# A change to a kernel

A Trainium2 kernel in raw Bass. Each change is traced through the code before it is run; then its result is given, and at the end why.

## The inputs

From the reference program:

~~~python
kernel_name = 'mk_vit_tower_d1_tok_img1024_r4_a5fa00'
~~~

The reference program's inputs, by name, type and shape:

~~~text
x: float32 [32, 3, 96, 96]
L0_tok_W: float32 [256, 768]
L0_tok_b: float32 [256]
L0_tok_pos_embd: float32 [1, 36, 256]
L0_attn_wq: float32 [1024, 256]
L0_attn_wk: float32 [256, 256]
L0_attn_wv: float32 [256, 256]
L0_attn_wo: float32 [256, 1024]
L0_attn_q_norm_w: float32 [64]
L0_attn_k_norm_w: float32 [64]
L0_ffn_w_q: float32 [256, 2048]
L0_ffn_bn_gamma: float32 [2048]
L0_ffn_bn_beta: float32 [2048]
L0_ffn_keys: float32 [8, 64, 2, 128]
L0_ffn_down_embed: float32 [4096, 256]
L0_ffn_up_embed: float32 [4096, 256]
~~~

## The kernel

This version passes the check below. Parts that the changes do not touch are left out, as marked.

~~~python
import concourse.bass as bass
from concourse import mybir
from contextlib import ExitStack
IMAGES = 32
PATCHES = 36
TOK = IMAGES * PATCHES
DIM = 256
FC = DIM // 128
PATCH_DIM = 768
KC = PATCH_DIM // 128
HEADS, KV_HEADS, HD = 16, 4, 64
REP = HEADS // KV_HEADS
QC = HEADS * HD // 128
GIMG = 3
GT = GIMG * PATCHES
NG = -(-IMAGES // GIMG)
PAD_TOK = NG * GT
FH, KD, KEYS, TOPK = 8, 128, 64, 8
NC2 = 2 * FH
EXPERTS = KEYS * KEYS
EC = EXPERTS // 128
NT = TOK // 128
# ... lines 23 to 26 left out
HG = 4
NHG = EC // HG
# ... lines 29 to 31 left out
def vit_block(nc, x_t, tok_w, tok_b, pos, ident_in, bias_in, wq_in, wkv_in, wo_in, qw_in, kw_in,
# ... lines 33 to 39 left out
    AX = mybir.AxisListType
    ds = bass.ds
    ctx = ExitStack()
    with ctx:
        def sb(name, shape, dt, scope=ctx):
            return scope.enter_context(nc.sbuf_tensor(name, shape, dt))
        def sem(name):
            return ctx.enter_context(nc.semaphore(name))
# ... lines 48 to 52 left out
        hT = sb("hT", [128, FC, PAD_TOK], fp32)
        xnT = sb("xnT", [128, FC, TOK], fp32)
        downT = sb("downT", [128, FC, EXPERTS], fp32)
        up = sb("up", [128, EC, DIM], fp32)
        ident = sb("ident", [128, 128], fp32)
# ... lines 58 to 64 left out
        tokw = sb("tokw", [128, KC, DIM], fp32, p1)
        posb = sb("posb", [128, FC, PATCHES], fp32, p1)
        tokb = sb("tokb", [128, FC], fp32, p1)
        wq = sb("wq", [128, FC, HEADS * HD], fp32, p1)
        wkv = sb("wkv", [128, FC, 2 * KV_HEADS * HD], fp32, p1)
# ... lines 70 to 73 left out
        bias = sb("bias", [GT, KV_HEADS, REP, GT], fp32, p1)
        d1 = sb("d1", [128, FC, GT], fp32, p1)
        sq1 = sb("sq1", [128, FC, GT], fp32, p1)
        sqq = sb("sqq", [GT, HEADS + KV_HEADS, HD], fp32, p1)
        msum = sb("msum", [GT, HEADS + KV_HEADS], fp32, p1)
# ... lines 79 to 82 left out
        qT = sb("qT", [128, QC, GT], fp32, p1)
        kT = sb("kT", [128, KV_HEADS // 2, GT], fp32, p1)
        vall = sb("vall", [GT, NG, KV_HEADS * HD], fp32, p1)
        vcur = sb("vcur", [GT, KV_HEADS * HD], fp32, p1)
        sm = sb("sm", [GT, KV_HEADS, REP, GT], fp32, p1)
        nmax = sb("nmax", [GT, KV_HEADS, REP], fp32, p1)
        psums = sb("psums", [GT, HEADS], fp32, p1)
# ... lines 90 to 94 left out
        p2 = ctx
# ... lines 96 to 103 left out
        top_i = sb("top_i", [128, NT, NC2, TOPK], fp32, p2)
# ... lines 105 to 127 left out
        picksT = sb("picksT", [128, 3, 128], fp16, p2)
# ... lines 129 to 136 left out
        sims = sb("sims", [128, 2, NT, KEYS], fp32, p3)
        p3.close()
        onehot_lo = sb("onehot_lo", [128, 128, 128], fp16, p2)
# ... lines 140 to 149 stand in the diff
        const_ready, iota_ready = sem("const_ready"), sem("iota_ready")
        embedded, posb_ready, h_ready = sem("embedded"), sem("posb_ready"), sem("h_ready")
# ... lines 152 to 158 stand in the diff
        biased = [sem(f"biased{g}") for g in range(KV_HEADS)]
        max_ready = [sem(f"max_ready{g}") for g in range(KV_HEADS)]
        exp_ready, pinv_ready, pn_ready, vcur_ready = sem("exp_ready"), sem("pinv_ready"), sem("pn_ready"), sem("vcur_ready")
        pt_ready, pt_copied_act, pt_copied_dve = sem("pt_ready"), sem("pt_copied_act"), sem("pt_copied_dve")
        o_ready, o_copied_act, o_copied_dve = sem("o_ready"), sem("o_copied_act"), sem("o_copied_dve")
        wo_ready, h2_ready = sem("wo_ready"), sem("h2_ready")
# ... lines 165 to 171 left out
        zs_ready, zi_ready, gate_ready, gate16_ready, gate2_ready = (sem(n) for n in ("zs_ready", "zi_ready", "gate_ready", "gate16_ready", "gate2_ready"))
        pickab_ready, mask_ready, masked_ready, key_ready = (sem(n) for n in ("pickab_ready", "mask_ready", "masked_ready", "key_ready"))
        expert_ready, elohi_ready, lohi2_ready = (sem(n) for n in ("expert_ready", "elohi_ready", "lohi2_ready"))
# ... lines 175 to 187 stand in the diff
            sp.dma_start(downT[:], down_in).then_inc(ld_down, 16)
            sp.dma_start(up[:], up_in).then_inc(ld_up, 16)
            sp.dma_start(gamma[:], gamma_in).then_inc(ld_gamma, 16)
# ... lines 191 to 193 left out
            sp.dma_start(wqc[:, 1], ffn_wq[1]).then_inc(ld_wqc[1], 16)
            sp.dma_start(keysT[:], keys_in).then_inc(ld_keys, 16)
            with sp.Fori(1, NC2 // 2) as j:
# ... lines 197 to 207 stand in the diff
            def mean_of_group(g, first=False):
                if not first:
                    pe.wait_ge(d_ready, g)
                    pe.wait_ge(vare_ready, g)
# ... lines 212 to 275 stand in the diff
                        last = mm(ps[:, 2 * b + f, 0:n], tokw[:, k, f * 128:(f + 1) * 128], xT[:, k, t0:t0 + n],
                                  start=k == 0, stop=k == KC - 1)
                        if k == KC - 1:
# ... lines 279 to 281 left out
            pe.wait_ge(ld_ident, 16)
# ... lines 283 to 310 stand in the diff
                    last = mm(ps[:, b, 0:BLK], mean_w[:], hT[:, f, b * BLK:(b + 1) * BLK], start=f == 0, stop=f == FC - 1)
# ... lines 312 to 345 left out
                router_sim(2 * j + 1, 1)
# ... lines 347 to 366 stand in the diff
                pe.wait_ge(gated, t + 1)
                for k in range(NTG):
                    if not (first and k < 4):
                        pe.wait_ge(acts_ready, t * NTG + k - 3)
                    for n in range(TG):
                        tok = k * TG + n
                        last = mm(ps[:, 2 + k % 4, n * EC:(n + 1) * EC], onehot_lo[:, :, tok], gated_hi[:, :, tok],
                                  start=True, stop=True)
                    last.then_inc(gate_mm, 1)
            def up_product(t, first=False):
                pe.wait_ge(acts_ready, (t + 1) * NTG)
                if not first:
                    pe.wait_ge(up_copied, t)
                for c in range(EC):
                    for f in range(FC):
                        last = mm(ps[:, 6 + f, 0:128], up[:, c, f * 128:(f + 1) * 128],
                                  act_h[:, ds(t % 2, 1), c, :].rearrange("p o t -> p (o t)"), start=c == 0, stop=c == EC - 1)
                last.then_inc(up_ready, 1)
# ... lines 385 to 409 stand in the diff
            act.dma_start(posb[:], pos).then_inc(ld_pos, 16)
            act.dma_start(tokb[:], tok_b).then_inc(ld_tokb, 16)
            act.dma_start(ident[:], ident_in).then_inc(ld_ident, 16)
# ... lines 413 to 416 left out
            def square_d(g, first=False):
                act.wait_ge(d_ready, g + 1)
# ... lines 419 to 433 stand in the diff
                  scale=rinv[:, HEADS + KV_HEADS:HEADS + KV_HEADS + 1]).then_inc(v_ready, 1)
# ... lines 435 to 488 stand in the diff
                act.wait_ge(d2_ready, b + 1)
# ... lines 490 to 496 left out
            def affine(c, s, first=False):
                act.wait_ge(bnb_ready, c + 1)
                if not first:
                    act.wait_ge(sim_ready, c - 1)
                for b in range(NB):
                    last = A(qb[:, s, b * BLK:(b + 1) * BLK], ps[:, 3 * s + b, 0:BLK], ACT.Identity,
                             bias=bnb[:, s:s + 1], scale=bna[:, s:s + 1])
                last.then_inc(qb_ready, 1)
            def copy_sim(c, s, first=False):
                act.wait_ge(sim_ready, c + 1)
                if not first:
                    act.wait_ge(topi_ready, c - 1)
                A(sims[:, s, 0:8, :].rearrange("p t k -> p (t k)"), ps[:, 6, :], ACT.Copy)
                A(sims[:, s, 8, :], ps[:, 7, 0:KEYS], ACT.Copy).then_inc(sim_copied, 1)
            affine(0, 0, first=True)
            affine(1, 1, first=True)
# ... lines 513 to 530 stand in the diff
            def copy_picks(t, first=False):
# ... lines 532 to 538 stand in the diff
                    act.wait_ge(sum_ready, t)
# ... lines 540 to 562 stand in the diff
            V = nc.vector
            def centre(g, first=False):
                dve.wait_ge(mean_ready, g + 1)
                if not first:
# ... lines 567 to 618 stand in the diff
                V.tensor_tensor(hT[:, :, ds(g * GT, GT)], hT[:, :, ds(g * GT, GT)],
                                ps[:, 6, 0:FC * GT].rearrange("p (f t) -> p f t", t=GT), ALU.add).then_inc(h2_ready, 1)
# ... lines 621 to 627 left out
            for b, (t0, n) in enumerate(blocks1):
                for f in range(FC):
                    dve.wait_ge(embedded, 2 * b + f + 1)
                    V.tensor_tensor(hT[:, f, t0:t0 + n].rearrange("p (b t) -> p b t", t=PATCHES),
                                    ps[:, 2 * b + f, 0:n].rearrange("p (b t) -> p b t", t=PATCHES),
                                    spread(posb[:, f, :], 1, n // PATCHES), ALU.add).then_inc(h_ready, 1)
            dve.wait_ge(h_ready, FC * len(blocks1))
# ... lines 635 to 669 stand in the diff
            dve.wait_ge(h2_ready, NG)
# ... lines 671 to 674 left out
            for b in range(NB):
                dve.wait_ge(root_ready, b + 1)
                V.reciprocal(root[:, b % 2], root[:, b % 2]).then_inc(rroot_ready, 1)
# ... lines 678 to 684 stand in the diff
                last.then_inc(stats_ready, 1)
                dve.wait_ge(stats_ready, c + 1)
                dve.nop(nofuse=True)
# ... lines 688 to 693 stand in the diff
                V.tensor_scalar(bna[:, s:s + 1], gamma[:, ds(c, 1)], rstd[:, 0:1], None, ALU.mult).then_inc(bna_ready, 1)
                dve.wait_ge(bna_ready, c + 1)
# ... lines 696 to 702 stand in the diff
                dve.nop(nofuse=True)
# ... lines 704 to 709 stand in the diff
                    last = V.max_index(best_i[:, s, t, :], best_s[:, s, t, :], sims[:, s, t, :])
# ... lines 711 to 734 stand in the diff
                for h in range(FH):
                    last = V.max(best[:, h, :], comb[:, h].rearrange("p a b -> p (a b)"))
                last.then_inc(best_ready, 1)
                dve.wait_ge(best_ready, t + 1)
# ... lines 739 to 744 stand in the diff
                dve.wait_ge(pick_ready, t + 1)
# ... lines 746 to 779 left out
            def one_hots(t, first=False):
# ... lines 781 to 794 left out
            def gate_hidden(t):
                dve.wait_ge(gelu_ready, (t + 1) * NHG)
                for k in range(NTG):
                    dve.wait_ge(gate_mm, t * NTG + k + 1)
                    h = act_h[:, ds(t % 2, 1), :, k * TG:(k + 1) * TG].rearrange("p o c t -> p (o c) t")
                    V.scalar_tensor_tensor(h, ps[:, 2 + k % 4, :].rearrange("p (t c) -> p c t", c=EC), 1.0 / GATE_SCALE, h,
# ... lines 801 to 815 stand in the diff
            P = nc.gpsimd
            NQK = HEADS + KV_HEADS + 1
# ... lines 818 to 823 left out
            def normalise_p(g, first=False):
                pool.wait_ge(pinv_ready, g + 1)
                if not first:
                    pool.wait_ge(pt_ready, g)
                P.tensor_tensor(pn[:], sm[:].rearrange("p a b k -> p (a b) k"), spread(pinv[:], 2, GT), ALU.mult).then_inc(pn_ready, 1)
# ... lines 829 to 835 stand in the diff
            P.memset(eps_ln[:], LN_EPS)
            P.memset(hT[:, :, TOK:PAD_TOK], 0.0).then_inc(const_ready, 1)
# ... lines 838 to 851 left out
            def batch_root(c):
                pool.wait_ge(bnv_ready, c + 1)
                P.tensor_tensor(rstd[:], bnv[:], half_neg[:, 0:1], ALU.pow).then_inc(rstd_ready, 1)
            def keep_top(c, s):
                pool.wait_ge(topi_ready, c + 1)
                P.tensor_copy(top_s[:, :, ds(c, 1), :].rearrange("p t o k -> p t (o k)"), best_s[:, s])
# ... lines 858 to 881 stand in the diff
    from concourse import mybir
# ... lines 883 to 891 left out
    hidden = (k > q) | (k < q - 16) | (k // PATCHES != q // PATCHES)
# ... lines 893 to 921 left out
~~~

## The check

Each version is built for the chip and then run in the instruction-level simulator with its race detector on. The run must end, and the outputs must be finite and agree with the reference within bounds. A version can fail by a data race, a semaphore race, a deadlock, NaN or inf, wrong values, a read of memory that it has not written, or a refusal by the build. The simulator fills memory that was never written with NaN and refuses most reads of bytes that still belong to an earlier tile. The race detector takes semaphore waits and drains, with what follows from them, as order. Queue order serves between TensorE's matmuls and transposes, except in the row-tile case below; on another engine it does not order a compute instruction's write after an earlier compute instruction's read, whatever the distance. It also counts as data races, when nothing orders them, two engines on one PSUM bank and 32-partition quadrant, reads included; two matmuls from different row tiles of one tiling mode into one bank and quadrant; and two Pool instructions in which different Q7 cores both read or both write the same 16 partitions, the cores being counted from each operand's start partition. A wait on an engine's compute instruction covers its earlier compute instructions. Most reads of SBUF or PSUM bytes last written under another tensor's name are refused, padding included.

## Change 1, to the kernel above

~~~diff
--- before.py
+++ after.py
@@ -140,10 +140,12 @@
         gated_hi = sb("gated_hi", [128, EC, 128], fp16, p2)
         act_h = sb("act_h", [128, 2, EC, 128], fp32, p2)
         upout = sb("upout", [128, FC, 128], fp32, p2)
-        outs = sb("outs", [128, 2, FC, 128], fp32, p2)
+        outs = sb("outs", [128, FC, 128], fp32, p2)
         ps = ctx.enter_context(nc.psum_tensor("ps", [128, 8, 512], fp32))
+        QK_PARTS = ((1, 0, 8), (2, 8, 8), (3, 16, 4))
         ld_x = [sem(f"ld_x{k}") for k in range(KC)]
-        ld_tokw, ld_pos, ld_tokb, ld_ident, ld_bias = (sem(n) for n in ("ld_tokw", "ld_pos", "ld_tokb", "ld_ident", "ld_bias"))
+        ld_tokw = [sem(f"ld_tokw{k}") for k in range(KC)]
+        ld_pos, ld_tokb, ld_ident, ld_bias = (sem(n) for n in ("ld_pos", "ld_tokb", "ld_ident", "ld_bias"))
         ld_wq, ld_wkv, ld_wo, ld_qw, ld_kw = (sem(n) for n in ("ld_wq", "ld_wkv", "ld_wo", "ld_qw", "ld_kw"))
         ld_gamma, ld_beta, ld_keys, ld_down, ld_up = (sem(n) for n in ("ld_gamma", "ld_beta", "ld_keys", "ld_down", "ld_up"))
         ld_wqc = [sem(f"ld_wqc{s}") for s in range(2)]
@@ -152,7 +154,8 @@
         kscale_ready = sem("kscale_ready")
         mean_ready, d_ready, sq_ready, var_ready = sem("mean_ready"), sem("d_ready"), sem("sq_ready"), sem("var_ready")
         q0_ready, q1_ready, kv_ready = sem("q0_ready"), sem("q1_ready"), sem("kv_ready")
-        sqq_ready, msum_ready, vare_ready = sem("sqq_ready"), sem("msum_ready"), sem("vare_ready")
+        sqq_ready = [sem(f"sqq_ready{n}") for n in range(3)]
+        msum_ready, vare_ready = sem("msum_ready"), sem("vare_ready")
         rmsv_ready, rinv_ready, v_ready, qkn_ready = sem("rmsv_ready"), sem("rinv_ready"), sem("v_ready"), sem("qkn_ready")
         qkt_ready, qkt_copied = sem("qkt_ready"), sem("qkt_copied")
         score_ready = [sem(f"score_ready{g}") for g in range(KV_HEADS)]
@@ -175,13 +178,13 @@
         picks_tr, picks_copied, lot_ready, lo_hot, hi_hot, gated = (sem(n) for n in ("picks_tr", "picks_copied", "lot_ready", "lo_hot", "hi_hot", "gated"))
         down_ready, gelu_ready, gate_mm, acts_ready = (sem(n) for n in ("down_ready", "gelu_ready", "gate_mm", "acts_ready"))
         up_ready, up_copied, sum_ready = sem("up_ready"), sem("up_copied"), sem("sum_ready")
-        stored = [sem(f"stored{s}") for s in range(2)]
+        stored = sem("stored")
         block = ctx.enter_context(nc.Block())
         blocks1 = [(0, 432), (432, 432), (864, 288)]
         @block.sync
         def _(sp):
-            sp.dma_start(tokw[:], tok_w).then_inc(ld_tokw, 16)
             for k in range(KC):
+                sp.dma_start(tokw[:, k, :], tok_w[:, k, :]).then_inc(ld_tokw[k], 16)
                 sp.dma_start(xT[:, k, :], x_t[k]).then_inc(ld_x[k], 16)
             sp.dma_start(bias[:], bias_in).then_inc(ld_bias, 16)
             sp.dma_start(wo[:], wo_in).then_inc(ld_wo, 16)
@@ -197,11 +200,10 @@
                 for s in range(2):
                     sp.wait_ge(fq_ready, 2 * j + s - 1)
                     sp.dma_start(wqc[:, s], ffn_wq[ds(2 * j + s, 1)].rearrange("o p f n -> p (o f) n")).then_inc(ld_wqc[s], 16)
-            for t in range(NT):
+            with sp.Fori(0, NT) as t:
                 sp.wait_ge(sum_ready, t + 1)
-                sp.dma_start(out[:, :, t * 128:(t + 1) * 128], outs[:, t % 2]).then_inc(stored[t % 2], 16)
-            sp.wait_ge(stored[0], 16 * ((NT + 1) // 2))
-            sp.wait_ge(stored[1], 16 * (NT // 2))
+                sp.dma_start(out[:, :, ds(t * 128, 128)], outs[:]).then_inc(stored, 16)
+            sp.wait_ge(stored, 16 * NT)
         @block.tensor
         def _(pe):
             mm = nc.tensor.matmul
@@ -212,64 +214,70 @@
                 for f in range(FC):
                     last = mm(ps[:, 0, 0:GT], mean_w[:], hT[:, f, ds(g * GT, GT)], start=f == 0, stop=f == FC - 1)
                 last.then_inc(mean_ready, 1)
-            def project_group(g, first=False):
+            def variance_of_group(g):
                 pe.wait_ge(sq_ready, g + 1)
                 for f in range(FC):
                     last = mm(ps[0:GT, 0, 256:257], sq1[:, f, :], mean_w[:, 0:1], start=f == 0, stop=f == FC - 1)
                 last.then_inc(var_ready, 1)
-                if not first:
-                    pe.wait_ge(qkt_copied, g)
-                for bank, w, c0, done in ((1, wq, 0, q0_ready), (2, wq, 512, q1_ready), (3, wkv, 0, kv_ready)):
-                    for f in range(FC):
-                        last = mm(ps[0:GT, bank, :], d1[:, f, :], w[:, f, c0:c0 + 512], start=f == 0, stop=f == FC - 1)
-                    last.then_inc(done, 1)
-            def transpose_qk(g):
+            def project(bank, w, c0, done):
+                for f in range(FC):
+                    last = mm(ps[0:GT, bank, :], d1[:, f, :], w[:, f, c0:c0 + 512], start=f == 0, stop=f == FC - 1)
+                last.then_inc(done, 1)
+            def transpose_qk(g, free=None):
                 pe.wait_ge(qkn_ready, g + 1)
-                pe.wait_ge(v_ready, g + 1)
+                if free is not None:
+                    pe.wait_ge(o_copied_act, free)
+                    pe.wait_ge(o_copied_dve, free)
                 flat = qkn[:].rearrange("p h d -> p (h d)")
                 for c in range(QC + KV_HEADS // 2):
-                    last = nc.tensor.transpose(ps[:, 1 + c // 4, (c % 4) * GT:(c % 4 + 1) * GT],
+                    last = nc.tensor.transpose(ps[:, (4, 5, 7)[c // 4], (c % 4) * GT:(c % 4 + 1) * GT],
                                                flat[:, c * 128:(c + 1) * 128], ident[0:GT, 0:GT])
                 last.then_inc(qkt_ready, 1)
-            def score_group(g, free):
+            def score_group(g, free=None):
                 pe.wait_ge(qkt_copied, g + 1)
-                if free is not None:
-                    pe.wait_ge(h2_ready, free)
-                for kv in range(KV_HEADS):
+                for kv in (0, 1, 3, 2):
+                    if kv == 2 and free is not None:
+                        pe.wait_ge(h2_ready, free)
                     r0 = 64 * (kv % 2)
                     for i in range(REP):
                         h = kv + KV_HEADS * i
                         last = mm(ps[0:GT, 4 + kv, i * GT:(i + 1) * GT], qT[r0:r0 + 64, h // 2, :],
                                   kT[r0:r0 + 64, kv // 2, :], start=True, stop=True)
                     last.then_inc(score_ready[kv], 1)
-            def attend_group(g, next_scores=True):
+            def transpose_p(g, next_scores=True):
                 pe.wait_ge(pn_ready, g + 1)
-                if next_scores:
-                    pe.wait_ge(biased[KV_HEADS - 1], g + 2)
-                else:
+                if not next_scores:
+                    pe.wait_ge(o_copied_act, g)
+                    pe.wait_ge(o_copied_dve, g)
                     pe.wait_ge(h2_ready, g)
-                for kv in range(KV_HEADS):
+                for kv in (0, 1, 3, 2):
+                    if next_scores:
+                        pe.wait_ge(biased[kv], g + 2)
                     for i in range(REP):
                         last = nc.tensor.transpose(ps[0:GT, 4 + kv, i * GT:(i + 1) * GT], pn[:, REP * kv + i, :],
                                                    ident[0:GT, 0:GT])
-                last.then_inc(pt_ready, 1)
+                    last.then_inc(pt_ready, 1)
+            def attend_group(g):
                 pe.wait_ge(vcur_ready, g + 1)
                 pe.wait_ge(pt_copied_act, g + 1)
-                pe.wait_ge(pt_copied_dve, g + 1)
                 for kv in range(KV_HEADS):
+                    if kv == 2:
+                        pe.wait_ge(pt_copied_dve, g + 1)
                     r0 = 64 * (kv % 2)
                     last = mm(ps[r0:r0 + 64, 4 + kv // 2, 0:REP * GT], vcur[:, kv * HD:(kv + 1) * HD],
                               pT[:, kv].rearrange("p i q -> p (i q)"), start=True, stop=True)
-                last.then_inc(o_ready, 1)
+                    if kv % 2:
+                        last.then_inc(o_ready, 1)
                 pe.wait_ge(o_copied_act, g + 1)
-                pe.wait_ge(o_copied_dve, g + 1)
                 for f in range(FC):
-                    for c in range(QC):
+                    for n, c in enumerate((0, 2, 4, 6, 1, 3, 5, 7)):
+                        if f == 0 and n == 4:
+                            pe.wait_ge(o_copied_dve, g + 1)
                         last = mm(ps[:, 6, f * GT:(f + 1) * GT], wo[:, c, f * 128:(f + 1) * 128], oT[:, c, :],
-                                  start=c == 0, stop=c == QC - 1)
+                                  start=n == 0, stop=n == QC - 1)
                 last.then_inc(wo_ready, 1)
-            pe.wait_ge(ld_tokw, 16)
             for k in range(KC):
+                pe.wait_ge(ld_tokw[k], 16)
                 pe.wait_ge(ld_x[k], 16)
                 for b, (t0, n) in enumerate(blocks1):
                     for f in range(FC):
@@ -283,28 +291,42 @@
             pe.wait_ge(ld_wq, 16)
             pe.wait_ge(ld_wkv, 16)
             mean_of_group(0, first=True)
-            project_group(0, first=True)
+            variance_of_group(0)
+            project(1, wq, 0, q0_ready)
+            project(2, wq, 512, q1_ready)
+            project(3, wkv, 0, kv_ready)
             mean_of_group(1)
             transpose_qk(0)
-            score_group(0, None)
-            project_group(1)
+            variance_of_group(1)
+            project(1, wq, 0, q0_ready)
+            score_group(0)
+            project(2, wq, 512, q1_ready)
+            project(3, wkv, 0, kv_ready)
             mean_of_group(2)
-            transpose_qk(1)
-            pe.wait_ge(biased[KV_HEADS - 1], 1)
-            score_group(1, None)
             pe.wait_ge(ld_wo, 16)
-            with pe.Fori(1, NG - 2) as i:
-                project_group(i + 1)
-                attend_group(i - 1)
-                mean_of_group(i + 2)
-                transpose_qk(i + 1)
-                score_group(i + 1, i)
-            project_group(NG - 1)
-            attend_group(NG - 3)
-            transpose_qk(NG - 1)
-            score_group(NG - 1, NG - 2)
-            attend_group(NG - 2)
-            attend_group(NG - 1, next_scores=False)
+            def attention_step(i, first=False, projections=True, means=True):
+                if first:
+                    for kv in range(KV_HEADS):
+                        pe.wait_ge(biased[kv], 1)
+                transpose_qk(i + 1, None if first else i)
+                if projections:
+                    variance_of_group(i + 2)
+                    project(1, wq, 0, q0_ready)
+                score_group(i + 1, None if first else i)
+                if projections:
+                    project(2, wq, 512, q1_ready)
+                    project(3, wkv, 0, kv_ready)
+                transpose_p(i)
+                if means:
+                    mean_of_group(i + 3)
+                attend_group(i)
+            attention_step(0, first=True)
+            with pe.Fori(1, NG - 3) as i:
+                attention_step(i)
+            attention_step(NG - 3, means=False)
+            attention_step(NG - 2, projections=False, means=False)
+            transpose_p(NG - 1, next_scores=False)
+            attend_group(NG - 1)
             for b in range(NB):
                 pe.wait_ge(h2_ready, NG)
                 for f in range(FC):
@@ -347,20 +369,24 @@
             router_q(NC2 - 1, 1, 16 * (NC2 // 2))
             router_sim(NC2 - 2, 0)
             router_sim(NC2 - 1, 1)
-            def down_product(t, k, first=False):
-                if not first:
-                    pe.wait_ge(gelu_ready, t * NHG + k - 1)
-                for i in range(HG):
-                    c = HG * k + i
-                    for f in range(FC):
-                        last = mm(ps[:, k % 2, i * 128:(i + 1) * 128], downT[:, f, c * 128:(c + 1) * 128],
-                                  xnT[:, f, ds(t * 128, 128)], start=f == 0, stop=f == FC - 1)
-                last.then_inc(down_ready, 1)
-            def transpose_picks(t):
+            def down_products(t, picks=None):
+                for k in range(NHG):
+                    if k == 0 and picks is not None:
+                        pe.wait_ge(picks_copied, picks)
+                    if picks is not None or k > 1:
+                        pe.wait_ge(gelu_ready, t * NHG + k - 1)
+                    for i in range(HG):
+                        c = HG * k + i
+                        for f in range(FC):
+                            last = mm(ps[:, k % 2, i * 128:(i + 1) * 128], downT[:, f, c * 128:(c + 1) * 128],
+                                      xnT[:, f, ds(t * 128, 128)], start=f == 0, stop=f == FC - 1)
+                    last.then_inc(down_ready, 1)
+            def transpose_picks(t, hidden):
+                pe.wait_ge(gelu_ready, hidden * NHG)
                 pe.wait_ge(lohi2_ready, t + 1)
                 pe.wait_ge(gate2_ready, t + 1)
                 for n, a in enumerate((lo2, hi2, gate2)):
-                    last = nc.tensor.transpose(ps[:, 6, n * 128:(n + 1) * 128], a[:].rearrange("p a b -> p (a b)"), ident[:])
+                    last = nc.tensor.transpose(ps[:, 0, n * 128:(n + 1) * 128], a[:].rearrange("p a b -> p (a b)"), ident[:])
                 last.then_inc(picks_tr, 1)
             def gate_matrices(t, first=False):
                 pe.wait_ge(lo_hot, t + 1)
@@ -385,25 +411,23 @@
             pe.wait_ge(ld_down, 16)
             pe.wait_ge(ld_up, 16)
             pe.wait_ge(sim_copied, NC2)
-            for k in range(NHG):
-                down_product(0, k, first=k < 2)
-            transpose_picks(0)
-            def expert_tile(t, first=False, last=False):
-                gate_matrices(t, first)
-                if not last:
-                    for k in range(NHG - 2):
-                        down_product(t + 1, k)
-                    if not first:
-                        pe.wait_ge(up_copied, t)
-                    transpose_picks(t + 1)
-                    for k in range(NHG - 2, NHG):
-                        down_product(t + 1, k)
-                    pe.wait_ge(picks_copied, t + 2)
-                up_product(t, first)
-            expert_tile(0, first=True)
-            with pe.Fori(1, NT - 1) as t:
-                expert_tile(t)
-            expert_tile(NT - 1, last=True)
+            down_products(0)
+            transpose_picks(0, 1)
+            down_products(1, picks=1)
+            gate_matrices(0, first=True)
+            transpose_picks(1, 2)
+            up_product(0, first=True)
+            gate_matrices(1)
+            transpose_picks(2, 2)
+            down_products(2, picks=3)
+            with pe.Fori(2, NT - 1) as t:
+                gate_matrices(t)
+                transpose_picks(t + 1, t + 1)
+                up_product(t - 1)
+                down_products(t + 1, picks=t + 2)
+            gate_matrices(NT - 1)
+            up_product(NT - 2)
+            up_product(NT - 1)
         @block.scalar
         def _(act):
             A = nc.scalar.activation
@@ -419,15 +443,13 @@
                 if not first:
                     act.wait_ge(var_ready, g)
                 A(sq1[:], d1[:], ACT.Square).then_inc(sq_ready, 1)
-            def square_qk(g, first=False):
-                if not first:
-                    act.wait_ge(msum_ready, g)
-                act.wait_ge(q0_ready, g + 1)
-                A(sqq[:, 0:8, :].rearrange("p h d -> p (h d)"), ps[0:GT, 1, :], ACT.Square)
-                act.wait_ge(q1_ready, g + 1)
-                A(sqq[:, 8:16, :].rearrange("p h d -> p (h d)"), ps[0:GT, 2, :], ACT.Square)
-                act.wait_ge(kv_ready, g + 1)
-                A(sqq[:, 16:20, :].rearrange("p h d -> p (h d)"), ps[0:GT, 3, 0:256], ACT.Square).then_inc(sqq_ready, 1)
+            def square_qk(g, part, first=False):
+                bank, h0, n = QK_PARTS[part]
+                if not first:
+                    act.wait_ge(msum_ready, g * 3)
+                act.wait_ge((q0_ready, q1_ready, kv_ready)[part], g + 1)
+                A(sqq[:, h0:h0 + n, :].rearrange("p h d -> p (h d)"), ps[0:GT, bank, 0:n * HD],
+                  ACT.Square).then_inc(sqq_ready[part], 1)
             def copy_v(g):
                 act.wait_ge(rinv_ready, g + 1)
                 A(vall[:, ds(g, 1), :].rearrange("p o n -> p (o n)"), ps[0:GT, 3, 256:512], ACT.Copy,
@@ -435,54 +457,63 @@
             def copy_qk(g, first=False):
                 act.wait_ge(qkt_ready, g + 1)
                 if not first:
-                    act.wait_ge(score_ready[KV_HEADS - 1], g)
+                    act.wait_ge(score_ready[2], g)
                 for n in range(2):
-                    A(qT[:, 4 * n:4 * n + 4, :], ps[:, 1 + n, 0:4 * GT].rearrange("p (c t) -> p c t", t=GT), ACT.Copy)
-                A(kT[:], ps[:, 3, 0:2 * GT].rearrange("p (c t) -> p c t", t=GT), ACT.Copy,
+                    A(qT[:, 4 * n:4 * n + 4, :], ps[:, 4 + n, 0:4 * GT].rearrange("p (c t) -> p c t", t=GT), ACT.Copy)
+                A(kT[:], ps[:, 7, 0:2 * GT].rearrange("p (c t) -> p c t", t=GT), ACT.Copy,
                   scale=kscale[:, 0:1]).then_inc(qkt_copied, 1)
-            def exps(g):
-                for kv in range(KV_HEADS):
-                    act.wait_ge(max_ready[kv], g + 1)
-                    for i in range(REP):
-                        last = A(sm[:, kv, i, :], sm[:, kv, i, :], ACT.Exp, bias=nmax[:, kv, i:i + 1],
-                                 accum_out=psums[:, REP * kv + i:REP * kv + i + 1])
+            def exps(g, kv):
+                act.wait_ge(max_ready[kv], g + 1)
+                for i in range(REP):
+                    last = A(sm[:, kv, i, :], sm[:, kv, i, :], ACT.Exp, bias=nmax[:, kv, i:i + 1],
+                             accum_out=psums[:, REP * kv + i:REP * kv + i + 1])
                 last.then_inc(exp_ready, 1)
             def copy_pt(g):
-                act.wait_ge(pt_ready, g + 1)
+                act.wait_ge(pt_ready, g * KV_HEADS + 2)
                 for kv in range(2):
                     last = A(pT[:, kv].rearrange("p i q -> p (i q)"), ps[0:GT, 4 + kv, 0:REP * GT], ACT.Copy)
                 last.then_inc(pt_copied_act, 1)
             def copy_o(g):
-                act.wait_ge(o_ready, g + 1)
+                act.wait_ge(o_ready, g * 2 + 1)
                 A(oT[:, 0:QC:2, :], ps[:, 4, 0:REP * GT].rearrange("p (c t) -> p c t", t=GT), ACT.Copy).then_inc(o_copied_act, 1)
             act.wait_ge(kscale_ready, 1)
             square_d(0, first=True)
-            square_qk(0, first=True)
+            for part in range(3):
+                square_qk(0, part, first=True)
+            square_d(1)
             copy_v(0)
-            square_d(1)
             copy_qk(0, first=True)
-            exps(0)
-            square_qk(1)
+            square_qk(1, 0)
+            exps(0, 0)
+            exps(0, 1)
+            square_qk(1, 1)
+            exps(0, 3)
+            square_qk(1, 2)
+            exps(0, 2)
+            square_d(2)
             copy_v(1)
-            square_d(2)
-            copy_qk(1)
-            with act.Fori(1, NG - 2) as i:
-                exps(i)
-                square_qk(i + 1)
-                copy_pt(i - 1)
-                copy_v(i + 1)
-                copy_o(i - 1)
-                square_d(i + 2)
+            def attention_step(i, projections=True, means=True):
                 copy_qk(i + 1)
-            exps(NG - 2)
-            square_qk(NG - 1)
-            copy_pt(NG - 3)
-            copy_v(NG - 1)
-            copy_o(NG - 3)
-            copy_qk(NG - 1)
-            exps(NG - 1)
-            copy_pt(NG - 2)
-            copy_o(NG - 2)
+                if projections:
+                    square_qk(i + 2, 0)
+                exps(i + 1, 0)
+                exps(i + 1, 1)
+                if projections:
+                    square_qk(i + 2, 1)
+                exps(i + 1, 3)
+                if projections:
+                    square_qk(i + 2, 2)
+                copy_pt(i)
+                exps(i + 1, 2)
+                if means:
+                    square_d(i + 3)
+                copy_o(i)
+                if projections:
+                    copy_v(i + 2)
+            with act.Fori(0, NG - 3) as i:
+                attention_step(i)
+            attention_step(NG - 3, means=False)
+            attention_step(NG - 2, projections=False, means=False)
             copy_pt(NG - 1)
             copy_o(NG - 1)
             for b in range(NB):
@@ -513,18 +544,19 @@
             copy_sim(0, 0, first=True)
             affine(2, 0)
             copy_sim(1, 1, first=True)
-            with act.Fori(1, NC2 // 2 - 1) as j:
+            affine(3, 1)
+            with act.Fori(2, NC2 // 2) as j:
+                copy_sim(2 * j - 2, 0)
+                affine(2 * j, 0)
+                copy_sim(2 * j - 1, 1)
                 affine(2 * j + 1, 1)
-                copy_sim(2 * j, 0)
-                affine(2 * j + 2, 0)
-                copy_sim(2 * j + 1, 1)
-            affine(NC2 - 1, 1)
             copy_sim(NC2 - 2, 0)
             copy_sim(NC2 - 1, 1)
-            def gelu(t, k):
-                act.wait_ge(down_ready, t * NHG + k + 1)
-                A(act_h[:, ds(t % 2, 1), HG * k:HG * (k + 1), :].rearrange("p o c t -> p (o c t)"), ps[:, k % 2, :],
-                  ACT.Gelu_apprx_tanh).then_inc(gelu_ready, 1)
+            def gelus(t):
+                for k in range(NHG):
+                    act.wait_ge(down_ready, t * NHG + k + 1)
+                    A(act_h[:, ds(t % 2, 1), HG * k:HG * (k + 1), :].rearrange("p o c t -> p (o c t)"), ps[:, k % 2, :],
+                      ACT.Gelu_apprx_tanh).then_inc(gelu_ready, 1)
             def exp_gates(t):
                 act.wait_ge(dif_ready, t + 1)
                 A(ex[:], dif[:], ACT.Exp).then_inc(ex_ready, 1)
@@ -532,7 +564,7 @@
                 act.wait_ge(picks_tr, t + 1)
                 if not first:
                     act.wait_ge(gated, t)
-                A(picksT[:].rearrange("p n t -> p (n t)"), ps[:, 6, 0:384], ACT.Copy).then_inc(picks_copied, 1)
+                A(picksT[:].rearrange("p n t -> p (n t)"), ps[:, 0, 0:384], ACT.Copy).then_inc(picks_copied, 1)
             def copy_up(t, first=False):
                 act.wait_ge(up_ready, t + 1)
                 if not first:
@@ -540,23 +572,26 @@
                 for f in range(FC):
                     last = A(upout[:, f, :], ps[:, 6 + f, 0:128], ACT.Copy)
                 last.then_inc(up_copied, 1)
-            def expert_tile(t, first=False):
-                for k in range(3):
-                    gelu(t + 1, k)
-                exp_gates(t + 1)
-                for k in range(3, NHG - 2):
-                    gelu(t + 1, k)
+            exp_gates(0)
+            gelus(0)
+            exp_gates(1)
+            copy_picks(0, first=True)
+            gelus(1)
+            copy_picks(1)
+            copy_up(0, first=True)
+            exp_gates(2)
+            copy_picks(2)
+            exp_gates(3)
+            gelus(2)
+            with act.Fori(2, NT - 2) as t:
                 copy_picks(t + 1)
-                for k in range(NHG - 2, NHG):
-                    gelu(t + 1, k)
-                copy_up(t, first)
-            exp_gates(0)
-            for k in range(NHG):
-                gelu(0, k)
-            copy_picks(0, first=True)
-            expert_tile(0, first=True)
-            with act.Fori(1, NT - 1) as t:
-                expert_tile(t)
+                exp_gates(t + 2)
+                copy_up(t - 1)
+                gelus(t + 1)
+            copy_picks(NT - 1)
+            copy_up(NT - 3)
+            gelus(NT - 1)
+            copy_up(NT - 2)
             copy_up(NT - 1)
         @block.vector
         def _(dve):
@@ -567,52 +602,49 @@
                     dve.wait_ge(kv_ready, g)
                     dve.wait_ge(sq_ready, g)
                 V.tensor_tensor(d1[:], hT[:, :, ds(g * GT, GT)], spread(ps[:, 0, 0:GT], 1, FC), ALU.subtract).then_inc(d_ready, 1)
-            def rms_sums(g, first=False):
+            def layer_norm_variance(g, first=False):
                 dve.wait_ge(var_ready, g + 1)
                 if not first:
                     dve.wait_ge(rinv_ready, g)
                 V.tensor_scalar(rmsv[:, HEADS + KV_HEADS:], ps[0:GT, 0, 256:257], LN_EPS, None, ALU.add)
                 V.tensor_scalar(vare[:], ps[0:GT, 0, 256:257], LN_EPS, RMS_EPS, ALU.add, ALU.mult).then_inc(vare_ready, 1)
-                dve.wait_ge(sqq_ready, g + 1)
-                V.reduce_sum(msum[:], sqq[:], AX.X).then_inc(msum_ready, 1)
-                dve.wait_ge(msum_ready, g + 1)
+            def rms_sums(g, part):
+                _, h0, n = QK_PARTS[part]
+                dve.wait_ge(sqq_ready[part], g + 1)
+                V.reduce_sum(msum[:, h0:h0 + n], sqq[:, h0:h0 + n, :], AX.X).then_inc(msum_ready, 1)
+            def rms_values(g):
+                dve.wait_ge(msum_ready, g * 3 + 3)
                 dve.wait_ge(vare_ready, g + 1)
                 V.tensor_scalar(rmsv[:, 0:HEADS + KV_HEADS], msum[:], 1.0 / HD, vare[:, 0:1], ALU.mult, ALU.add).then_inc(rmsv_ready, 1)
             def normalise_qk(g, first=False):
                 dve.wait_ge(rinv_ready, g + 1)
                 if not first:
                     dve.wait_ge(qkt_ready, g)
-                for bank, h0, n in ((1, 0, 8), (2, 8, 8), (3, 16, 4)):
+                for bank, h0, n in QK_PARTS:
                     if bank == 3:
                         dve.wait_ge(v_ready, g + 1)
                     last = V.tensor_tensor(qkn[:, h0:h0 + n, :], ps[0:GT, bank, 0:n * HD].rearrange("p (h d) -> p h d", d=HD),
                                            spread(rinv[:, h0:h0 + n], 2, HD), ALU.mult)
                 last.then_inc(qkn_ready, 1)
-            def bias_scores(g, first=False):
-                if not first:
+            def add_bias(g, kv, first=False):
+                if kv == 0 and not first:
                     dve.wait_ge(pn_ready, g)
-                def add_bias(kv):
-                    dve.wait_ge(score_ready[kv], g + 1)
-                    V.tensor_tensor(sm[:, kv].rearrange("p i k -> p (i k)"), ps[0:GT, 4 + kv, 0:REP * GT],
-                                    bias[:, kv].rearrange("p i k -> p (i k)"), ALU.add).then_inc(biased[kv], 1)
-                def neg_max(kv):
-                    dve.wait_ge(biased[kv], g + 1)
-                    V.reduce_max(nmax[:, kv, :], sm[:, kv], AX.X, negate=True).then_inc(max_ready[kv], 1)
-                add_bias(0)
-                for kv in range(1, KV_HEADS):
-                    add_bias(kv)
-                    neg_max(kv - 1)
-                neg_max(KV_HEADS - 1)
+                dve.wait_ge(score_ready[kv], g + 1)
+                V.tensor_tensor(sm[:, kv].rearrange("p i k -> p (i k)"), ps[0:GT, 4 + kv, 0:REP * GT],
+                                bias[:, kv].rearrange("p i k -> p (i k)"), ALU.add).then_inc(biased[kv], 1)
+            def neg_max(g, kv):
+                dve.wait_ge(biased[kv], g + 1)
+                V.reduce_max(nmax[:, kv, :], sm[:, kv], AX.X, negate=True).then_inc(max_ready[kv], 1)
             def invert_sums(g):
-                dve.wait_ge(exp_ready, g + 1)
+                dve.wait_ge(exp_ready, (g + 1) * KV_HEADS)
                 V.reciprocal(pinv[:], psums[:]).then_inc(pinv_ready, 1)
             def copy_pt(g):
-                dve.wait_ge(pt_ready, g + 1)
+                dve.wait_ge(pt_ready, (g + 1) * KV_HEADS)
                 for kv in range(2, KV_HEADS):
                     last = V.tensor_copy(pT[:, kv].rearrange("p i q -> p (i q)"), ps[0:GT, 4 + kv, 0:REP * GT])
                 last.then_inc(pt_copied_dve, 1)
             def copy_o(g):
-                dve.wait_ge(o_ready, g + 1)
+                dve.wait_ge(o_ready, (g + 1) * 2)
                 V.tensor_copy(oT[:, 1:QC:2, :], ps[:, 5, 0:REP * GT].rearrange("p (c t) -> p c t", t=GT)).then_inc(o_copied_dve, 1)
             def residual(g):
                 dve.wait_ge(wo_ready, g + 1)
@@ -635,35 +667,47 @@
             dve.wait_ge(const_ready, 1)
             dve.wait_ge(ld_bias, 16)
             centre(0, first=True)
-            rms_sums(0, first=True)
+            layer_norm_variance(0, first=True)
+            for part in range(3):
+                rms_sums(0, part)
+            rms_values(0)
+            centre(1)
             normalise_qk(0, first=True)
-            centre(1)
-            bias_scores(0, first=True)
-            rms_sums(1)
+            def softmax_step(g, first=False, projections=True):
+                if projections:
+                    layer_norm_variance(g + 1)
+                add_bias(g, 0, first)
+                if projections:
+                    rms_sums(g + 1, 0)
+                add_bias(g, 1, first)
+                neg_max(g, 0)
+                add_bias(g, 3, first)
+                neg_max(g, 1)
+                add_bias(g, 2, first)
+                neg_max(g, 3)
+                neg_max(g, 2)
+                if projections:
+                    rms_sums(g + 1, 1)
+                    rms_sums(g + 1, 2)
+                    rms_values(g + 1)
+            softmax_step(0, first=True)
+            centre(2)
             invert_sums(0)
             normalise_qk(1)
-            centre(2)
-            bias_scores(1)
-            with dve.Fori(1, NG - 2) as i:
-                rms_sums(i + 1)
-                invert_sums(i)
-                copy_pt(i - 1)
-                normalise_qk(i + 1)
-                copy_o(i - 1)
-                residual(i - 1)
-                centre(i + 2)
-                bias_scores(i + 1)
-            rms_sums(NG - 1)
-            invert_sums(NG - 2)
-            copy_pt(NG - 3)
-            normalise_qk(NG - 1)
-            copy_o(NG - 3)
-            residual(NG - 3)
-            bias_scores(NG - 1)
-            copy_pt(NG - 2)
-            invert_sums(NG - 1)
-            copy_o(NG - 2)
-            residual(NG - 2)
+            def attention_step(i, projections=True, means=True):
+                softmax_step(i + 1, projections=projections)
+                copy_pt(i)
+                if means:
+                    centre(i + 3)
+                invert_sums(i + 1)
+                copy_o(i)
+                if projections:
+                    normalise_qk(i + 2)
+                residual(i)
+            with dve.Fori(0, NG - 3) as i:
+                attention_step(i)
+            attention_step(NG - 3, means=False)
+            attention_step(NG - 2, projections=False, means=False)
             copy_pt(NG - 1)
             copy_o(NG - 1)
             residual(NG - 1)
@@ -678,7 +722,7 @@
                 dve.wait_ge(rroot_ready, b + 1)
                 V.tensor_tensor(xnT[:, :, b * BLK:(b + 1) * BLK], xnT[:, :, b * BLK:(b + 1) * BLK],
                                 spread(root[:, b % 2], 1, FC), ALU.mult).then_inc(xn_ready, 1)
-            def batch_norm(c, s, first=False):
+            def batch_variance(c, s):
                 dve.wait_ge(fq_ready, c + 1)
                 for b in range(NB):
                     last = V.bn_stats(stats[:, b, :], ps[:, 3 * s + b, 0:BLK])
@@ -688,6 +732,7 @@
                 V.bn_aggr(mv[:], stats[:].rearrange("p b n -> p (b n)")).then_inc(mv_ready, 1)
                 dve.wait_ge(mv_ready, c + 1)
                 V.tensor_scalar(bnv[:], mv[:, 1:2], LN_EPS, None, ALU.add).then_inc(bnv_ready, 1)
+            def batch_scale(c, s, first=False):
                 dve.wait_ge(rstd_ready, c + 1)
                 if not first:
                     dve.wait_ge(qb_ready, c - 1)
@@ -696,7 +741,7 @@
                 V.tensor_scalar(bnm[:], mv[:, 0:1], bna[:, s:s + 1], None, ALU.mult).then_inc(bnm_ready, 1)
                 dve.wait_ge(bnm_ready, c + 1)
                 V.tensor_scalar(bnb[:, s:s + 1], beta[:, ds(c, 1)], bnm[:, 0:1], None, ALU.subtract).then_inc(bnb_ready, 1)
-            def top_keys(c, s, first=False):
+            def top_values(c, s, first=False):
                 dve.wait_ge(sim_copied, c + 1)
                 if not first:
                     dve.wait_ge(top_kept, c - 1)
@@ -704,6 +749,7 @@
                 for t in range(NT):
                     last = V.max(best_s[:, s, t, :], sims[:, s, t, :])
                 last.then_inc(tops_ready, 1)
+            def top_places(c, s):
                 dve.wait_ge(tops_ready, c + 1)
                 dve.nop(nofuse=True)
                 for t in range(NT):
@@ -711,24 +757,25 @@
                 last.then_inc(topi_ready, 1)
             dve.wait_ge(ld_gamma, 16)
             dve.wait_ge(ld_beta, 16)
-            batch_norm(0, 0, first=True)
-            batch_norm(1, 1, first=True)
-            top_keys(0, 0, first=True)
-            batch_norm(2, 0)
-            top_keys(1, 1, first=True)
-            with dve.Fori(1, NC2 // 2 - 1) as j:
-                batch_norm(2 * j + 1, 1)
-                top_keys(2 * j, 0)
-                batch_norm(2 * j + 2, 0)
-                top_keys(2 * j + 1, 1)
-            batch_norm(NC2 - 1, 1)
-            top_keys(NC2 - 2, 0)
-            top_keys(NC2 - 1, 1)
-            def choose(t, first=False):
+            for c in range(2):
+                batch_variance(c, c)
+                batch_scale(c, c, first=True)
+            def router_step(c, s, first=False):
+                batch_variance(c, s)
+                top_values(c - 2, s, first)
+                batch_scale(c, s)
+                top_places(c - 2, s)
+            router_step(2, 0, first=True)
+            router_step(3, 1, first=True)
+            with dve.Fori(2, NC2 // 2) as j:
+                router_step(2 * j, 0)
+                router_step(2 * j + 1, 1)
+            for s in range(2):
+                top_values(NC2 - 2 + s, s)
+                top_places(NC2 - 2 + s, s)
+            def best_scores(t, first=False):
                 sx = top_s[:, ds(t, 1), 0:FH, :].rearrange("p o h k -> p (o h) k")
                 sy = top_s[:, ds(t, 1), FH:NC2, :].rearrange("p o h k -> p (o h) k")
-                ix = top_i[:, ds(t, 1), 0:FH, :].rearrange("p o h k -> p (o h) k")
-                iy = top_i[:, ds(t, 1), FH:NC2, :].rearrange("p o h k -> p (o h) k")
                 V.tensor_tensor(comb[:], spread(sx, 3, TOPK), spread(sy, 2, TOPK), ALU.add).then_inc(comb_ready, 1)
                 dve.wait_ge(comb_ready, t + 1)
                 dve.nop(nofuse=True)
@@ -739,6 +786,9 @@
                 if not first:
                     dve.wait_ge(ex_ready, t)
                 V.tensor_tensor(dif[:], best[:], best[:, :, 0:1].broadcast_to([128, FH, TOPK]), ALU.subtract).then_inc(dif_ready, 1)
+            def choose(t, first=False):
+                ix = top_i[:, ds(t, 1), 0:FH, :].rearrange("p o h k -> p (o h) k")
+                iy = top_i[:, ds(t, 1), FH:NC2, :].rearrange("p o h k -> p (o h) k")
                 for h in range(FH):
                     last = V.max_index(pick[:, h, :], best[:, h, :], comb[:, h].rearrange("p a b -> p (a b)"))
                 last.then_inc(pick_ready, 1)
@@ -801,15 +851,20 @@
                                            ALU.mult, ALU.mult).then_inc(acts_ready, 1)
             dve.wait_ge(top_kept, NC2)
             dve.wait_ge(iota_ready, 1)
+            best_scores(0, first=True)
             choose(0, first=True)
+            best_scores(1)
             one_hots(0, first=True)
-            gate_hidden(0)
             choose(1)
-            one_hots(1)
-            with dve.Fori(1, NT - 1) as t:
+            def expert_step(t):
                 gate_hidden(t)
-                choose(t + 1)
+                best_scores(t + 2)
                 one_hots(t + 1)
+                choose(t + 2)
+            with dve.Fori(0, NT - 2) as t:
+                expert_step(t)
+            gate_hidden(NT - 2)
+            one_hots(NT - 1)
             gate_hidden(NT - 1)
         @block.gpsimd
         def _(pool):
@@ -829,7 +884,7 @@
             def current_v(g, first=False):
                 pool.wait_ge(v_ready, g + 1)
                 if not first:
-                    pool.wait_ge(o_ready, g)
+                    pool.wait_ge(o_ready, g * 2)
                 P.tensor_copy(vcur[:], vall[:, ds(g, 1), :].rearrange("p o n -> p (o n)")).then_inc(vcur_ready, 1)
             P.memset(mean_w[:], 1.0 / DIM)
             P.memset(half_neg[:], -0.5)
@@ -858,24 +913,21 @@
                 P.tensor_copy(top_i[:, :, ds(c, 1), :].rearrange("p t o k -> p t (o k)"), best_i[:, s]).then_inc(top_kept, 1)
             batch_root(0)
             batch_root(1)
-            keep_top(0, 0)
-            batch_root(2)
-            keep_top(1, 1)
-            with pool.Fori(1, NC2 // 2 - 1) as j:
+            with pool.Fori(1, NC2 // 2) as j:
+                batch_root(2 * j)
+                keep_top(2 * j - 2, 0)
                 batch_root(2 * j + 1)
-                keep_top(2 * j, 0)
-                batch_root(2 * j + 2)
-                keep_top(2 * j + 1, 1)
-            batch_root(NC2 - 1)
+                keep_top(2 * j - 1, 1)
             keep_top(NC2 - 2, 0)
             keep_top(NC2 - 1, 1)
-            def final_sum(t, s, wait_store):
+            def final_sum(t, first=False):
                 pool.wait_ge(up_copied, t + 1)
-                if wait_store is not None:
-                    pool.wait_ge(stored[s], wait_store)
-                P.tensor_tensor(outs[:, s], upout[:], hT[:, :, ds(t * 128, 128)], ALU.add).then_inc(sum_ready, 1)
-            for t in range(NT):
-                final_sum(t, t % 2, 16 * (t // 2) if t >= 2 else None)
+                if not first:
+                    pool.wait_ge(stored, t * 16)
+                P.tensor_tensor(outs[:], upout[:], hT[:, :, ds(t * 128, 128)], ALU.add).then_inc(sum_ready, 1)
+            final_sum(0, first=True)
+            with pool.Fori(1, NT) as t:
+                final_sum(t)
 def kernel(**inputs):
     import numpy as np
     import concourse.bacc as bacc
~~~

### Trace

1. Hunks in order.
 - `outs` loses its two slots, `QK_PARTS` appears, and `ld_tokw` becomes six semaphores.
 - `sqq_ready` becomes three semaphores and `stored` becomes one.
 - SP splits the `tokw` load and stores in a `Fori`.
 - PE attention: q/k transposes move to banks 4, 5, 7. Score order becomes 0, 1, 3, 2. `pt_ready` rises 4 per group and `o_ready` 2. The loop is re-pipelined.
 - PE experts: picks move to bank 0 and `up_product` runs one tile late.
 - ACT: `square_qk` and `exps` are split, with `exp_ready` rising 4 per group. The router loop is re-indexed and the experts reordered.
 - DVE: `rms_sums`, `bias_scores`, `batch_norm`, `top_keys` and `choose` are split and interleaved.
 - Pool: `current_v` threshold, router loop and `final_sum` loop change.

2. Loads and store. PE waits `ld_tokw[k]` and `ld_x[k]` before reading slice k. Each semaphore has one DMA, so 16 means landed. For the store, `final_sum(t)` waits `stored >= 16t` and SP waits `sum_ready >= t+1`. At t=1 Pool waits 16, and at t=8 it waits 128. Only one DMA is in flight, so the shared semaphore cannot be filled early. `outs` shrinks by 1 KiB per partition.

3. Start of attention (NG=11). `mean_of_group(1)` waits `d_ready 1, vare_ready 1`, so DVE has finished with bank 0. `variance_of_group(1)` waits `sq_ready 2`, which follows `centre(1)`. Does `project(1, ...)` for group 1 overwrite bank 1 too soon? It follows `transpose_qk(0)`, which waits `qkn_ready 1`. `normalise_qk` waits `v_ready` before bank 3, so banks 1 to 3 are free for both readers. The removed direct `v_ready` wait is thereby implied.

4. Banks 4, 5, 7. At step 0, `transpose_qk(1)` follows all four `biased[kv] >= 1`. At a middle step i=4, `transpose_qk(5, 4)` waits both `o_copied` at 4, freeing banks 4 and 5 of group 3. Bank 7 last held `transpose_p(3)` for kv 3, and `attend_group(3)` waited `pt_copied_dve 4`. The columns reach 4·108=432, within a bank. Scores(5) wait `qkt_copied 6`. Bank 6 is written last, under `h2_ready 4`, after `residual(3)`. Row tiles 0 and 64 use separate banks.

5. `qT` reuse: `copy_qk` waits `score_ready[2] >= g`. kv 2 is now the last score issued, so the wait covers the other three.

6. `transpose_p(i)` waits `biased[kv] >= i+2` per bank. ACT's `copy_pt` waits 4g+2, when kv 0 and 1 are done (banks 4, 5). DVE waits 4g+4 (banks 6, 7). PE writes O into bank 4 and then 5 after `pt_copied_act`, and kv 2 waits `pt_copied_dve`. `copy_o` on ACT waits 2g+1 and reads bank 4 while PE writes bank 5, a different bank. The output product takes even c first (ACT's half of `oT`), and odd c after `o_copied_dve`. Start and stop follow n, so accumulation is right.

7. `normalise_p` still says `pool.wait_ge(pt_ready, g)` although `pt_ready` now rises by 4. For g=1 the value 1 covers only kv 0 of `transpose_p(0)`. Can Pool overwrite `pn` while PE reads kv 1 to 3? It also waits `pinv_ready >= g+1`. That increment is in `invert_sums(1)`, which DVE issues after `copy_pt(0)` has waited `pt_ready >= 4`. At the last group, `invert_sums(10)` likewise follows `copy_pt(9)`, with `pt_ready >= 40`. The order therefore holds through DVE, and all increments come from PE.

8. Softmax buffers. `add_bias(g, 0)` waits `pn_ready g`. That implies Pool has read `sm` and `pinv`, DVE has read `psums`, and ACT's 4g exps are finished. It covers `sm`, `nmax`, `psums` and `pinv`. `rms_sums(g+1)` rewrites `msum` after `rms_values(g)` read it. `layer_norm_variance(g+1)` waits `rinv_ready g+1`, which follows `rmsv_ready`. `square_qk` waits `msum_ready 3g`. `centre(i+3)` waits `kv_ready` and `sq_ready` i+3, freeing `d1`.

9. Deadlock, step 0.
 - ACT runs `copy_qk(1)`, part 0, exps 0 and 1, part 1, exps 3, part 2, `copy_pt(0)`, exps 2.
 - DVE runs `layer_norm_variance(2)`, bias 0, the part 0 sums, the other biases and the maxima, then the other sums. Part 0 is squared from PE's first projection, before the scores.
 - `copy_pt(0)` on ACT needs only biases 0 and 1, and `pn_ready 1`.
 - `centre(3)` needs `mean_of_group(3)`, issued after `transpose_p(0)`. `copy_v(2)` follows `copy_o(0)`, and DVE's `normalise_qk(2)` comes after its own `copy_o(0)`.
 - No cycle appears. Pool's call order is in lines left out. The root/invert order feeding it (root 2, invert 1) is unchanged.
 - Tail: means reach group 10 at i=7. Step 8 projects 10 and step 9 scores 10. `transpose_p(10)` waits both `o_copied 10` and `h2_ready 10`.

10. Router. ACT's sequence is affine 0, 1, sim 0, affine 2, sim 1, affine 3, sim 2, the same as before, ending with sims 14 and 15. DVE now holds `mv` across `top_values`, which does not touch it. `batch_variance(c)` rewrites `bnv` after `rstd_ready c` was waited, and `mv` after `bnm_ready c`. Pool's `rstd` write follows `bnv_ready c+1`, later than `bna_ready c`. `top_values(c-2)` waits `top_kept c-3`, and Pool does that keep before `batch_root(c-1)`. `var(4)` needs q4, which needs at most sim 2 and `sim_copied 2`. Final counts are 16 each. No cycle is visible.

11. Experts (NT=9), bank 0. `transpose_picks(t, hidden)` waits every gelu of tiles below `hidden`, so banks 0 and 1 are drained. `down_products` waits `picks_copied` before k=0. `transpose_picks(2, 2)` follows `gate_matrices(1)`, whose one-hots need the second picks copy.

12. `act_h`: `gelus(t+1)` writes slot (t+1)%2, last read by `up_product(t-1)`. ACT's `copy_up(t-1)` waits `up_ready t` first, and `copy_up(0)` precedes `gelus(2)`. The tail runs `copy_up(6)`, `gelus(8)`, then 7 and 8. `up_product` waits `up_copied` before reusing banks 6 and 7.

13. Expert progress. DVE `best_scores(2)` follows `gate_hidden(0)`. ACT `exp_gates(2)` follows `copy_up(0)`, which needs only `acts_ready` of tile 0. `choose(2)` gets `ex_ready 3` and feeds `transpose_picks(2)`, then `copy_picks(2)`. `exp_gates(3)` needs `best_scores(3)` after `gate_hidden(1)`, whose gelus are done. In the loop, ACT at t=2 takes picks 3, exp 4, up 1, gelus 3, matching PE's order. The last trip gives exp 8, and DVE ends with gate 7, one-hots 8, gate 8.

14. `comb` reuse: `best_scores(t+1)` follows `choose(t)`, which waits `pick_ready`, so the `max_index` reads are finished. `lo2`, `hi2` and `gate2` are rewritten by `choose(t+1)` after `one_hots(t)`. Its wait on the picks copy is in left-out lines. `onehot_lo` is rewritten after `gate_hidden(t)` saw every `gate_mm`.

15. Weighing. No fault was met. The riskiest place is `pn` under the stale-looking `pt_ready, g`, closed by `dve.wait_ge(pt_ready, (g + 1) * KV_HEADS)` ahead of `invert_sums`. The remaining risk lies in unseen Pool order and phase-boundary waits. The forecast is a pass.

Verdict before the run: it passes the check (chance of passing: 82 in 100).

### Result

The version passed the check.

## Why change 1 passed

A near version failed with a data race:

~~~text
RaceCondition: Single-core race (core 0)
WRITE(vcur) without proper synchronization with prior op READ(vcur) which is PE instruction #139, but this WRITE is only synchronized with PE instructions through #138.
Prior Instruction I-298 :  PE Matmult wait:S[pt_copied_dve]>=1 out=[dt.float32@ps_set+2560:[[4096, 64], [1, 432]]] in=[dt.float32@pT_set+864:[[1728, 108], [1, 432]], dt.float32@vcur_set+128:[[256, 108], [1, 64]]] start_tensor_calc=True stop_tensor_calc=True tile_size=(128, 64) tile_position=(0, 0) 
Current Instruction I-3599 :  PL TensorCopy out=[dt.float32@vcur_set:[[256, 108], [1, 256]]] in=[dt.float32@vall_set:R[Pool_tmp_3604][[2816, 108], [1, 256]]]  update:S[vcur_ready]++1
~~~

From that version to this one:

~~~diff
--- before.py
+++ after.py
@@ -885,5 +885,5 @@
                 pool.wait_ge(v_ready, g + 1)
                 if not first:
-                    pool.wait_ge(o_ready, g)
+                    pool.wait_ge(o_ready, g * 2)
                 P.tensor_copy(vcur[:], vall[:, ds(g, 1), :].rearrange("p o n -> p (o n)")).then_inc(vcur_ready, 1)
             P.memset(mean_w[:], 1.0 / DIM)
~~~

`current_v(g)` overwrites the single `vcur` that `attend_group(g - 1)` reads in four matmuls. In the kernel before the change, `o_ready` rose once per group, after the last of them. Now `if kv % 2: last.then_inc(o_ready, 1)` raises it after kv 1 and again after kv 3. `pool.wait_ge(o_ready, g * 2)` therefore waits for kv 3 of the previous group, and by the check's rule a wait on an engine's compute instruction covers its earlier compute instructions.

The near version kept `pool.wait_ge(o_ready, g)`. For g = 1 the value 1 comes from kv 1. The message fits: the unprotected read, PE #139, carries `wait:S[pt_copied_dve]>=1` and reads `vcur_set+128`, which is kv 2 (2·64 = 128). Pool's TensorCopy is ordered only through #138. `v_ready >= 2` does not help, since ACT issues `copy_v(1)` before its first `copy_o`.

`pool.wait_ge(pt_ready, g)` in `normalise_p` also looks stale. It is covered by `pinv_ready`: `invert_sums(g)` follows DVE's `copy_pt(g - 1)`, which waits `pt_ready` at 4g.

On a chip. No chip run of this version is shown, and a pass in the simulator leaves that open.

The trace in hindsight. The forecast was right. The reasons have a gap, though: step 1 lists the `current_v` threshold, but no later step tests it, and the near version broke exactly there. Step 6 has `o_ready` passing 2g+1 for bank 4, yet never asks who else waits on that semaphore. Step 7 did this work for `pt_ready`, and its numbers (4 for g = 1, 40 for g = 10) recount correctly. Step 15 then named `pn` as the riskiest place, leaving `vcur` out. Steps 9, 10, 11 and 14 rested partly on left-out lines: Pool's attention order, the router products, and the waits in `one_hots` and `choose`. The pass settles those doubts for the simulator only.

To carry over. When a change makes a semaphore rise more often per trip, list every wait on it on all engines. For each wait, recount which instruction the threshold now covers, or find the other wait that covers the rest.
